# A change to a kernel

A Trainium2 kernel in raw Bass. Each change is traced through the code before it is run; then its result is given, and at the end why.

## The inputs

The reference program's inputs, by name, type and shape:

~~~text
x: float32 [64, 32, 256]
ctx_1024: float32 [64, 257, 256]
L0_xattn_Wk: float32 [256, 256]
L0_xattn_Wv: float32 [256, 256]
L0_xattn_bv: float32 [256]
L0_xattn_Wq: float32 [256, 256]
L0_xattn_bq: float32 [256]
L0_xattn_Wo: float32 [256, 256]
L0_xattn_bo: float32 [256]
L0_attn_w_qkv: float32 [256, 3072]
L0_attn_w_gate: float32 [256, 1024]
L0_attn_w_out: float32 [1024, 256]
L0_ffn_gate_w: float32 [8, 256]
L0_ffn_w1: float32 [8, 1024, 256]
L0_ffn_w2: float32 [8, 256, 1024]
L0_ffn_w3: float32 [8, 1024, 256]
~~~

## The kernel

This version passes the check below. Parts that the changes do not touch are left out, as marked.

~~~python
from contextlib import ExitStack
import numpy as np
import concourse.bass as bass
from concourse import mybir
F32 = mybir.dt.float32
F32R = mybir.dt.float32r
I32 = mybir.dt.int32
U32 = mybir.dt.uint32
ALU = mybir.AluOpType
ACT = mybir.ActivationFunctionType
AX = mybir.AxisListType
P = 128
B, T, D = 64, 32, 256
S = 257
DC = D // P
BT = P // T
NT = B // BT
KC = S // P
H, HD = 16, 64
HF = H * HD
FC = HF // P
E, HID = 8, 1024
HC = HID // P
TOP = 2
SLOT_TILES = (TOP * NT * P + E * (P - 1)) // P
SLOTS = SLOT_TILES * P
MAXT = NT
LN_EPS = 1e-5
DEN_EPS = 1e-6
C_ID = 0
C_MASK = C_ID + P
C_TWOS = C_MASK + T
C_LOW = C_TWOS + P
C_ONES = C_LOW + P
C_BATCH = C_ONES + P
C_IOTA = C_BATCH + BT
C_STEP = C_IOTA + E
C_TILE = C_STEP + MAXT
# ... lines 39 to 42 left out
C_END = C_EPS2 + 1
def constants():
    c = np.zeros((P, C_END), np.float32)
    p = np.arange(P)
    c[:, C_ID:C_ID + P] = p[:, None] == p[None, :]
    c[:, C_MASK:C_MASK + T] = p[:, None] % T <= np.arange(T)[None, :]
    c[:, C_TWOS:C_TWOS + P] = 2.0 * (p[:, None] // T == p[None, :] // T)
    c[:, C_LOW:C_LOW + P] = p[:, None] < p[None, :]
    c[:, C_ONES:C_ONES + P] = 1.0
    c[:, C_BATCH:C_BATCH + BT] = p[:, None] // T == np.arange(BT)[None, :]
    c[:, C_IOTA:C_IOTA + E] = np.arange(E)
    c[:, C_STEP:C_STEP + MAXT] = P * np.arange(MAXT)
    c[:, C_TILE:C_TILE + SLOT_TILES] = np.arange(SLOT_TILES)
    c[:, C_I128:C_I128 + P] = p[None, :]
    c[:, C_ID1:C_ID1 + NT] = p[:, None] + P * np.arange(NT)[None, :] + 1
    c[:, C_SPARE1] = p + NT * P + 1
    c[:, C_EPS2] = 2.0 * DEN_EPS
    return c
def wait(eng, sem, value):
    if isinstance(value, int) and value <= 0:
        return
    eng.wait_ge(sem, value)
def skewed(eng, step, first, lo, hi, last):
    for t in range(first, lo):
        step(t, t % 2)
    with eng.Fori(0, (hi - lo) // 2) as i:
        for u in range(2):
            step(lo + 2 * i + u, (lo + u) % 2)
    for t in range(hi, last):
        step(t, t % 2)
def valid(t, n):
    return not isinstance(t, int) or 0 <= t < n
def program(nc, a, out):
    with ExitStack() as ctx:
        build(nc, ctx, a, out)
def build(nc, ctx, a, out):
    BASE = 16512
    TOP_ADDR = 229344
    EXP_BYTES = 2 * DC * HID * 4
    W13_AT = TOP_ADDR - E * EXP_BYTES
    EARLY = 2
    LATE_AT = W13_AT + EARLY * EXP_BYTES
    slab = ctx.enter_context(nc.sbuf_tensor("slab", [P, (TOP_ADDR - BASE) // 4], F32))
    at = {"low": BASE, "late": LATE_AT}
    def place(name, shape, dtype=F32, where="low"):
        n = 4
        for d in shape[1:]:
            n *= d
        t = nc.alloc_sbuf_tensor_at(name, shape, dtype, offset=at[where])
        at[where] += (n + 31) // 32 * 32
        return t
# ... lines 94 to 97 left out
    half = place("half", [P, NT])
    sq = place("sq", [P, NT])
    eps = place("eps", [P, 1])
    tile_e = place("tile_e", [P, SLOT_TILES], I32)
    slot_row = place("slot_row", [P, SLOT_TILES], I32)
    slot_w = place("slot_w", [P, SLOT_TILES])
    experts_at = at["low"]
    x_all = place("x_all", [P, NT, D])
    gw = place("gw", [P, DC, E])
    w_out_hi = nc.alloc_sbuf_tensor_at("w_out_hi", [P, FC, D], F32R, offset=at["low"])
    w_out = place("w_out", [P, FC, D])
    shared = at["low"]
    w13 = nc.alloc_sbuf_tensor_at("w13", [P, E, 2, DC, HID], F32, offset=W13_AT)
    ident = con[:, C_ID:C_ID + P]
    ones = con[:, C_ONES:C_ONES + P]
    wa_hi = nc.alloc_sbuf_tensor_at("wa_hi", [P, DC, 4 * HF], F32R, offset=TOP_ADDR - 2 * DC * 4 * HF * 4)
    wa_lo = nc.alloc_sbuf_tensor_at("wa_lo", [P, DC, 4 * HF], F32R, offset=TOP_ADDR - DC * 4 * HF * 4)
    SW = 512
    NPIECE = DC * 4 * HF // SW
    assert NPIECE == NT
    wq = place("wq", [P, DC, D], where="late")
    wk = place("wk", [P, DC, D], where="late")
    wv = place("wv", [P, DC, D], where="late")
    wo = place("wo", [P, DC, D], where="late")
    stage = place("stage", [P, 2, SW], where="late")
# ... lines 123 to 146 left out
    zero = place("zero", [P, D])
    assert at["low"] <= W13_AT and at["late"] <= TOP_ADDR - 2 * DC * 4 * HF * 4, (at, W13_AT)
    at["low"], at["late"] = shared, LATE_AT
    att = place("att", [P, 2, FC, 2, T], where="late")
    den = place("den", [P, 2, FC * 2 * T], where="late")
# ... lines 152 to 160 left out
    v_sb = place("v_sb", [P, 2, HF])
    gol = nc.alloc_sbuf_tensor_at("gol", [P, 2, FC, 2 * P], F32R, offset=at["low"])
    goT = place("goT", [P, 2, FC, 2 * P])
    xn2 = place("xn2", [P, 2, D])
    assert at["low"] <= W13_AT, (at, W13_AT)
    PC = 1024
    at["low"] = experts_at + 10 * PC * 4
    at["late"] = LATE_AT
    xn3 = place("xn3", [P, NT, D], where="late")
    assert at["late"] <= LATE_AT + EXP_BYTES
    xT3 = place("xT3", [P, 2, DC, P])
    IN_SLOTS = 4
# ... lines 173 to 198 left out
    spare = place("spare", [P, SLOT_TILES])
    assert at["low"] <= W13_AT, (at, W13_AT)
    at["low"] = experts_at
    w_hi = place("w_hi", [P, 6, PC], F32R)
    w_lo = place("w_lo", [P, 6, PC], F32R)
    xs_sb = place("xs_sb", [P, D])
    xh = place("xh", [P, DC, P], F32R)
    xl = place("xl", [P, DC, P], F32R)
    h_sb = place("h_sb", [P, HID])
    hh = place("hh", [P, HC, P], F32R)
    hl = place("hl", [P, HC, P], F32R)
    w2_sb = place("w2_sb", [P, HC, D])
    y_sb = place("y_sb", [P, D])
    assert at["low"] <= W13_AT, (at, W13_AT)
    ps = ctx.enter_context(nc.psum_tensor("ps", [P, 8, 512], F32))
    xn_d = nc.dram_tensor("xn_d", ((NT + 1) * P, D), F32, kind="Internal").ap()
    def sem(name):
        return ctx.enter_context(nc.semaphore(name))
    l_con, l_wx, l_wo, l_z = (sem(n) for n in ("l_con", "l_wx", "l_wo", "l_z"))
    XQ = 4
    l_x = [sem(f"l_x{q}") for q in range(XQ)]
    l_stage = [sem("l_stage0"), sem("l_stage1")]
    l_ctxT = [sem("l_ctxT0"), sem("l_ctxT1")]
    l_ctxN = [sem("l_ctxN0"), sem("l_ctxN1")]
    l_w13 = sem("l_w13")
    s_st, s_var, s_part, s_sqrt, s_rstd, s_bvb, s_mm, s_ev, s_zero, s_split_hi, s_split_lo = (
        sem(n) for n in ("s_st", "s_var", "s_part", "s_sqrt", "s_rstd", "s_bvb", "s_mm", "s_ev", "s_zero", "s_split_hi", "s_split_lo"))
    (x_ln, x_tr, x_xnT, x_qk, x_qkT, x_sc, x_max, x_nmax, x_exp, x_plast, x_pt, x_pT, x_pv, x_norm, x_ct, x_cT,
     x_out, x_bias, x_x1, x_bn) = (sem("x_" + n) for n in (
         "ln", "tr", "xnT", "qk", "qkT", "sc", "max", "nmax", "exp", "plast", "pt", "pT", "pv", "norm", "ct", "cT",
         "out", "bias", "x1", "bn"))
    (a_ln, a_tr, a_hi, a_lo, a_qk, a_neg, a_e, a_qku, a_gt, a_gtu, a_v, a_vu, a_sc, a_att, a_den, a_de, a_rec, a_norm,
     a_num, a_o, a_y, a_x2, a_bn) = (sem("a_" + n) for n in (
         "ln", "tr", "hi", "lo", "qk", "neg", "e", "qk_used", "gate", "gate_used", "v", "v_used", "sc", "att", "den",
         "de", "rec", "norm", "num", "o", "y", "x2", "bn"))
    a_gh, a_gl, a_wh, a_wl, a_wr = (sem("a_" + n) for n in ("gate_hi", "gate_lo", "w_out_hi", "w_out_lo", "w_out_round"))
    g_ln, g_tr, g_xT, g_mm, g_sc, g_max, g_idx, r_step, r_d, r_e1, r_sum, r_in, r_tab, r_map, r_done = (
        sem(n) for n in ("g_ln", "g_tr", "g_xT", "g_mm", "g_sc", "g_max", "g_idx", "r_step", "r_d", "r_e1",
                         "r_sum", "r_in", "r_tab", "r_map", "r_done"))
    g_keep = sem("g_keep")
    o_init = sem("o_init")
    (f_xs, f_xtr, f_xh, f_xl, f_up, f_dn, f_uhi, f_ulo, f_dhi, f_dlo, f_silu, f_h, f_t, f_hh, f_hl, f_y,
     f_st) = (sem("f_" + n) for n in (
         "xs", "xtr", "xh", "xl", "up", "dn", "uhi", "ulo", "dhi", "dlo", "silu", "h", "t", "hh", "hl",
         "y", "st"))
    f_w2 = [sem("f_w2a"), sem("f_w2b")]
    block = ctx.enter_context(nc.Block())
    X_LO, X_HI = 4, 12
    @block.sync
    def _(sp):
        for buf, name in ((wq, "Wq"), (wk, "Wk"), (wv, "Wv"), (wo, "WoT")):
            sp.dma_start(buf[:, :, :], a[name].rearrange("(c p) n -> p c n", p=P)).then_inc(l_wx, 16)
        for buf, name in ((bqc, "bq"), (bvc, "bv"), (bor, "bo")):
            sp.dma_start(buf[:, :], a[name]).then_inc(l_wx, 16)
        sp.dma_start(con[:, :], a["con"]).then_inc(l_con, 16)
        for q in range(XQ):
            n = NT // XQ
            sp.dma_start(x_all[:, q * n:(q + 1) * n, :], a["x"][:, q * n:(q + 1) * n, :]).then_inc(l_x[q], 16)
        def load(t, p):
            if not valid(t, NT):
                return
            wait(sp, x_sc, t - 1)
            sp.dma_start(ctx_t[:, p, :, :, :].rearrange("p b c s -> p (b c s)"), a["ctxT"][t, :, :]).then_inc(l_ctxT[p], 16)
            wait(sp, x_pv, t - 1)
            sp.dma_start(ctx_n[:, p, :, :, :].rearrange("p b c d -> p (b c d)"), a["ctxN"][t, :, :]).then_inc(l_ctxN[p], 16)
            sp.dma_start(ctx_l[:, p, :], a["ctxL"][t, :, :]).then_inc(l_ctxN[p], 16)
            wait(sp, s_split_lo, t - 1)
            sp.dma_start(stage[:, p, :], a["w_a"][:, bass.ds(t * SW, SW)]).then_inc(l_stage[p], 16)
        for t in range(2):
            load(t, t)
        sp.dma_start(w_out[:, :, :], a["w_out"].rearrange("(c p) n -> p c n", p=P)).then_inc(l_wo, 16)
        sp.dma_start(gw[:, :, :], a["gate"].rearrange("(c p) n -> p c n", p=P)).then_inc(l_wo, 16)
        for t in range(2, X_LO):
            load(t, t % 2)
        with sp.Fori(0, (X_HI - X_LO) // 2) as i:
            for u in range(2):
                load(X_LO + 2 * i + u, u)
        for t in range(X_HI, NT):
            load(t, t % 2)
        def load_expert(e):
            sp.dma_start(w13[:, e, :, :, :].rearrange("p w c h -> p (w c h)"), a["w13"][e, :, :]).then_inc(l_w13, 16)
        for e in range(EARLY):
            load_expert(e)
        sp.wait_ge(a_v, 4 * NT // 2)
        for e in range(E // 2, E):
            load_expert(e)
        sp.wait_ge(a_num, NT // 2)
        sp.wait_ge(a_y, NT // 2)
        for e in range(EARLY + 1, E // 2):
            load_expert(e)
        sp.wait_ge(a_x2, NT // 2)
        sp.dma_start(out[0:NT * P, :].rearrange("(t p) d -> p t d", p=P), x_all[:, :, :]).then_inc(o_init, 16)
        for q in range(XQ):
            sp.wait_ge(g_ln, (q + 1) * NT // XQ)
            ts = slice(q * NT // XQ, (q + 1) * NT // XQ)
            sp.dma_start(xn_d[ts.start * P:ts.stop * P, :].rearrange("(t p) d -> p t d", p=P), xn3[:, ts, :]).then_inc(g_keep, 16)
        sp.wait_ge(g_keep, 16 * XQ)
        sp.wait_ge(g_tr, NT)
        load_expert(EARLY)
        def load_w2(t):
            e = sp.value_load(tile_e[0:1, bass.ds(t, 1)], min_val=0, max_val=E - 1)
            for c in range(2):
                wait(sp, f_dlo, 2 * (t - 1) + c + 1)
                sp.dma_start(w2_sb[:, c * HC // 2:(c + 1) * HC // 2, :].rearrange("p c d -> p (c d)"),
                             a["w2"][bass.ds(e, 1), :, c * HC // 2 * D:(c + 1) * HC // 2 * D].rearrange("e p n -> (e p) n")).then_inc(f_w2[c], 16)
        sp.wait_ge(r_done, 1)
        load_w2(0)
        with sp.Fori(1, SLOT_TILES) as t:
            load_w2(t)
        sp.wait_ge(f_st, 16 * SLOT_TILES)
    @block.gpsimd
    def _(pool):
        pool.memset(zero[:, :], 0.0).then_inc(s_zero, 1)
        pool.wait_ge(s_zero, 1)
        pool.dma_start(xn_d[NT * P:, :], zero[:, :]).then_inc(l_z, 16)
        pool.dma_start(out[NT * P:, :], zero[:, :]).then_inc(l_z, 16)
        pool.wait_ge(s_ev, 6)
        hi_all = wa_hi[:, :, :].rearrange("p c n -> p (c n)")
        lo_all = wa_lo[:, :, :].rearrange("p c n -> p (c n)")
        with pool.Fori(0, NT // 2) as i:
            for p in range(2):
                t = 2 * i + p
                pool.wait_ge(x_ln, t + 1)
                row = x_all[:, bass.ds(t, 1), :].rearrange("p a d -> p (a d)")
                pool.tensor_tensor(row, row, bias[:, :], ALU.add).then_inc(x_bias, 1)
                pool.wait_ge(l_stage[p], 16 * i + 16)
                pool.tensor_copy(hi_all[:, bass.ds(t * SW, SW)], stage[:, p, :]).then_inc(s_split_hi, 1)
                pool.wait_ge(s_split_hi, t + 1)
                pool.tensor_tensor(lo_all[:, bass.ds(t * SW, SW)], stage[:, p, :],
                                   hi_all[:, bass.ds(t * SW, SW)].bitcast(F32), ALU.subtract).then_inc(s_split_lo, 1)
        def gather(t):
            if not valid(t, SLOT_TILES):
                return
            wait(pool, f_xtr, t)
            pool.indirect_dma_start(xs_sb[:, :], None, xn_d, bass.IndirectOffsetOnAxis(slot_row[:, t:t + 1], 0)).then_inc(f_xs, 16)
        pool.wait_ge(l_z, 32)
        pool.wait_ge(o_init, 16)
        pool.wait_ge(r_done, 1)
        pool.wait_ge(g_keep, 16 * XQ)
        def scatter(t):
            if not valid(t, SLOT_TILES):
                return
            pool.wait_ge(f_y, t + 1)
            wait(pool, f_st, 16 * t)
            pool.indirect_dma_start(out, bass.IndirectOffsetOnAxis(slot_row[:, t:t + 1], 0), y_sb[:, :], None,
                                    compute_op=ALU.add).then_inc(f_st, 16)
        gather(0)
# ... lines 346 to 350 left out
    def _(pe):
        def mm3(dst, l_hi, l_lo, r_hi, r_lo, first, last):
            pe.matmul(dst, l_hi, r_hi, start=first, stop=False)
            pe.matmul(dst, l_hi, r_lo, start=False, stop=False)
            return pe.matmul(dst, l_lo, r_hi, start=False, stop=last)
# ... lines 356 to 377 left out
        def tr(t, p):
            if not valid(t, NT):
                return
            wait(pe, x_ln, t + 1)
            wait(pe, x_xnT, t)
            for dc in range(DC):
                m = pe.transpose(ps[:, 2, dc * P:(dc + 1) * P], xn[:, p, dc * P:(dc + 1) * P], ident)
            m.then_inc(x_tr, 1)
# ... lines 386 to 406 left out
        def p_tr(t, p):
            if not valid(t, NT):
                return
            wait(pe, x_plast, t + 1)
            wait(pe, x_pT, t)
            for kc in range(KC):
                pe.transpose(ps[:, 4, kc * P:(kc + 1) * P], prob[:, p, kc * P:(kc + 1) * P], ident)
            pe.transpose(ps[0:BT, 4, KC * P:(KC + 1) * P], p_last[:, p, :], ident).then_inc(x_pt, 1)
# ... lines 415 to 426 left out
        def c_tr(t, p):
            if not valid(t, NT):
                return
            wait(pe, x_norm, t + 1)
            wait(pe, x_cT, t)
            for dc in range(DC):
                m = pe.transpose(ps[:, 6, dc * P:(dc + 1) * P], cn[:, dc * P:(dc + 1) * P], ident)
            m.then_inc(x_ct, 1)
        def proj(t, p):
            if not valid(t, NT):
                return
            wait(pe, x_cT, t + 1)
            wait(pe, x_x1, t)
            for dc in range(DC):
                m = pe.matmul(ps[:, 7, 0:D], cT[:, dc, :], w_vo[:, dc, :], start=dc == 0, stop=dc == DC - 1)
            m.then_inc(x_out, 1)
        def xstep(t, p):
            scores(t, p)
            tr(t + 2, p)
            pv(t - 1, 1 - p)
            qk(t + 1, 1 - p)
            p_tr(t, p)
            c_tr(t - 1, 1 - p)
            proj(t - 2, p)
        skewed(pe, xstep, -2, X_LO, X_HI, NT + 2)
        NR = NT // 2
# ... lines 453 to 462 left out
        def across(bank, f):
            for half in range(2):
                cols = slice(f + half * P, f + (half + 1) * P)
                for dc in range(DC):
                    m = mm3(ps[:, bank, half * 2 * P:(half + 1) * 2 * P], wa_hi[:, dc, cols], wa_lo[:, dc, cols],
                            xT_hi[:, dc, :], xT_lo[:, dc, :], dc == 0, dc == DC - 1)
            return m
        def a_qks(r, ns):
            for n in ns:
                if n < 4:
                    wait(pe, a_vu, 4 * (r - 1) + n + 1)
                else:
                    wait(pe, a_qku, 8 * r + n - 3)
                across(n % 4, (n % 2) * HF + (n // 2) * 2 * P).then_inc(a_qk, 1)
        def a_gates(r):
            for n in range(4):
                wait(pe, a_qku, 8 * r + n + 5)
                across(n, 3 * HF + n * 2 * P).then_inc(a_gt, 1)
        def a_values(r):
            for n in range(4):
                s, j = n // 2, n % 2
                wait(pe, a_gtu, 4 * r + n + 1)
                f = 2 * HF + j * 512
                for dc in range(DC):
                    m = mm3(ps[:, n, :], xT_hi[:, dc, s * P:(s + 1) * P], xT_lo[:, dc, s * P:(s + 1) * P],
                            wa_hi[:, dc, f:f + 512], wa_lo[:, dc, f:f + 512], dc == 0, dc == DC - 1)
                m.then_inc(a_v, 1)
        def a_scores(r):
            wait(pe, a_qku, 8 * r + 8)
# ... lines 492 to 502 left out
        def a_dens(r):
            wait(pe, a_att, 2 * r + 2)
            for s in range(2):
                pe.matmul(ps[:, 4 + s, :], con[:, C_TWOS:C_TWOS + P], att[:, s, :, :, :].rearrange("p c h t -> p (c h t)"),
                          start=True, stop=True).then_inc(a_den, 1)
        def a_nums(r):
# ... lines 509 to 511 left out
            for s in range(2):
                for c in range(FC):
                    for h in range(2):
                        for b in range(BT):
                            rows = slice(b * T, (b + 1) * T)
                            m = pe.matmul(ps[h * HD:(h + 1) * HD, 4 + b, (2 * c + s) * T:(2 * c + s + 1) * T],
                                          v_sb[rows, s, (2 * c + h) * HD:(2 * c + h + 1) * HD], att[rows, s, c, h, :],
                                          start=True, stop=True, tile_position=(b * T, h * HD))
            m.then_inc(a_num, 1)
        def a_proj(r, u):
            wait(pe, a_gl, 4 * r + 4)
            wait(pe, a_wr, 4)
            for s in range(2):
                rows = slice(s * P, (s + 1) * P)
                for c in range(FC):
                    m = mm3(ps[:, 6, s * D:(s + 1) * D], goh[:, c, rows], gol[:, u, c, rows], w_out_hi[:, c, :], w_out_lo[:, c, :],
                            c == 0, c == FC - 1)
            m.then_inc(a_y, 1)
        def astep(r, u):
            now, before = valid(r, NR), valid(r - 1, NR)
            if now:
                wait(pe, a_lo, r + 1)
                a_qks(r, range(0, 2))
            if before:
                a_dens(r - 1)
            if now:
                a_qks(r, range(2, 8))
                a_gates(r)
            if before:
                a_nums(r - 1)
            if now:
                a_values(r)
            a_trs(r + 1)
            if before:
                a_proj(r - 1, 1 - u)
            if now:
                a_scores(r)
# ... lines 549 to 553 left out
        def gstep(t, p):
            if valid(t, NT):
                wait(pe, g_ln, t + 1)
                wait(pe, g_xT, t - 1)
                for dc in range(DC):
                    m = pe.transpose(ps[:, p, dc * P:(dc + 1) * P],
                                     xn3[:, t, dc * P:(dc + 1) * P], ident)
                m.then_inc(g_tr, 1)
            if valid(t - 1, NT):
                wait(pe, g_xT, t)
# ... lines 564 to 579 left out
        def xtr(t):
            if not valid(t, SLOT_TILES):
                return
            wait(pe, f_xs, 16 * (t + 1))
            wait(pe, f_xl, t)
            for dc in range(DC):
                m = pe.transpose(ps[:, 6, dc * P:(dc + 1) * P], xs_sb[:, dc * P:(dc + 1) * P], ident)
            m.then_inc(f_xtr, 1)
        def up(t):
# ... lines 589 to 591 left out
            for c in range(4):
                wait(pe, f_silu if c % 2 == 0 else f_h, 2 * t - 1 + c // 2)
                wait(pe, f_ulo, 4 * t + c + 1)
                for dc in range(DC):
                    cols = slice(dc * 512, (dc + 1) * 512)
# ... lines 597 to 613 left out
        def htr(t):
            if not valid(t, SLOT_TILES):
                return
            wait(pe, f_h, 2 * t + 2)
            wait(pe, f_hl, t)
            for c in range(HC):
                m = pe.transpose(ps[:, 4 + c // 4, (c % 4) * P:(c % 4 + 1) * P], h_sb[:, c * P:(c + 1) * P], ident)
            m.then_inc(f_t, 1)
        def fstep(t):
            up(t)
            xtr(t + 1)
            down(t - 1)
            htr(t)
# ... lines 627 to 634 left out
    def _(act):
        act.wait_ge(s_mm, 1)
        act.activation(m_qk[:, :, :], ps[:, 0, :].rearrange("p (c d) -> p c d", c=DC), ACT.Copy).then_inc(s_ev, 1)
        act.wait_ge(s_mm, 2)
        act.activation(c_qk[:, :], ps[:, 1, 0:DC], ACT.Copy).then_inc(s_ev, 1)
        act.wait_ge(s_mm, 3)
        act.activation(w_vo[:, :, :], ps[:, 2, :].rearrange("p (c d) -> p c d", c=DC), ACT.Copy).then_inc(s_ev, 1)
        act.wait_ge(s_mm, 4)
        act.activation(bias[:, :], ps[:, 3, 0:D], ACT.Copy).then_inc(s_ev, 3)
        def deviation(n):
            act.wait_ge(s_var, n + 1)
            act.activation(rstd[n][:, :], rstd[n][:, :], ACT.Sqrt, bias=eps[:, 0:1]).then_inc(s_sqrt, 1)
        deviation(0)
        def xT_ev(t, p):
            if not valid(t, NT):
                return
            wait(act, x_tr, t + 1)
            wait(act, x_qk, t - 1)
            act.activation(xnT[:, p, :, :], ps[:, 2, 0:D].rearrange("p (c d) -> p c d", c=DC), ACT.Copy).then_inc(x_xnT, 1)
        def qk_ev(t, p):
            if not valid(t, NT):
                return
            wait(act, x_qk, t + 1)
            wait(act, x_sc, t - 1)
            for dc in range(DC):
                m = act.activation(qkT[:, p, dc, :], ps[:, 3, dc * P:(dc + 1) * P], ACT.Identity, bias=c_qk[:, dc:dc + 1])
            m.then_inc(x_qkT, 1)
        def exp(t, p):
            if not valid(t, NT):
                return
            wait(act, x_nmax, t + 1)
            wait(act, x_pt, t - 1)
            act.activation(prob[:, p, 0:S], ps[:, p, 0:S], ACT.Exp, bias=nmx[:, p, :], scale=D ** -0.5,
                           accum_out=rs[:, p, :]).then_inc(x_exp, 1)
        def pT_ev(t, p):
            if not valid(t, NT):
                return
            wait(act, x_pt, t + 1)
            wait(act, x_pv, t - 1)
            act.activation(pT[:, p, :, :], ps[:, 4, 0:KC * P].rearrange("p (c d) -> p c d", c=KC), ACT.Copy)
            act.activation(pTl[:, p, :], ps[0:BT, 4, KC * P:(KC + 1) * P], ACT.Copy).then_inc(x_pT, 1)
        def cT_ev(t, p):
            if not valid(t, NT):
                return
            wait(act, x_ct, t + 1)
            wait(act, x_out, t)
            act.activation(cT[:, :, :], ps[:, 6, 0:D].rearrange("p (c d) -> p c d", c=DC), ACT.Copy).then_inc(x_cT, 1)
        def xstep(t, p):
            xT_ev(t + 2, p)
            exp(t, p)
            qk_ev(t + 1, 1 - p)
            pT_ev(t, p)
            cT_ev(t - 1, 1 - p)
        skewed(act, xstep, -2, X_LO, X_HI, NT + 1)
        deviation(1)
        NR = NT // 2
        def a_hi_ev(r):
            if not valid(r, NR):
                return
            wait(act, a_tr, r + 1)
            wait(act, a_v, 4 * r)
            act.activation(xT_hi[:, :, :], ps[:, 7, :].rearrange("p (c d) -> p c d", c=DC), ACT.Copy).then_inc(a_hi, 1)
        def elu_parts(r, ns):
            for n in ns:
# ... lines 699 to 704 left out
        def pair(t, n):
            return t[:, 2 * n:2 * n + 2, :].rearrange("p c n -> p (c n)")
        def w_out_round():
            act.wait_ge(l_wo, 32)
            for n in range(4):
                act.activation(pair(goh, n), pair(w_out, n), ACT.Copy).then_inc(a_wh, 1)
            for n in range(4):
                act.wait_ge(a_wl, n + 1)
                act.activation(pair(w_out_hi, n), pair(goh, n).bitcast(F32), ACT.Copy).then_inc(a_wr, 1)
        def gated_hi(r, u):
            wait(act, a_o, 4 * r + 4)
            wait(act, a_y, r)
            for n in range(4):
                act.activation(pair(goh, n), pair(goT[:, u, :, :], n), ACT.Copy).then_inc(a_gh, 1)
        def den_ev(r):
            for s in range(2):
                wait(act, a_den, 2 * r + s + 1)
                act.activation(den[:, s, :], ps[:, 4 + s, :], ACT.Identity, bias=con[:, C_EPS2:C_EPS2 + 1]).then_inc(a_de, 1)
        def astep(r, u):
            now, before = valid(r, NR), valid(r - 1, NR)
            if now:
                elu_parts(r, range(0, 2))
            if before:
                den_ev(r - 1)
            if now:
                elu_parts(r, range(2, 8))
                for n in range(4):
                    wait(act, a_gt, 4 * r + n + 1)
                    wait(act, a_y, r - 1)
                    act.activation(goT[:, u, 2 * n:2 * n + 2, :].rearrange("p c n -> p (c n)"), ps[:, n, :], ACT.Tanh,
                                   scale=0.5).then_inc(a_gtu, 1)
                if before:
                    gated_hi(r - 1, 1 - u)
                for n in range(4):
                    s, j = n // 2, n % 2
                    wait(act, a_v, 4 * r + n + 1)
                    wait(act, a_num, r)
                    act.activation(v_sb[:, s, j * 512:(j + 1) * 512], ps[:, n, :], ACT.Copy).then_inc(a_vu, 1)
            elif before:
                gated_hi(r - 1, 1 - u)
            a_hi_ev(r + 1)
            if r == 0:
                w_out_round()
        a_hi_ev(0)
        for r in range(NR + 1):
            astep(r, r % 2)
        deviation(2)
        def gstep(t, p):
            wait(act, g_tr, t + 1)
            wait(act, g_mm, t - 1)
            act.activation(xT3[:, p, :, :], ps[:, p, 0:D].rearrange("p (c d) -> p c d", c=DC), ACT.Copy).then_inc(g_xT, 1)
        skewed(act, gstep, 0, 4, NT, NT)
        act.wait_ge(r_d, 1)
        act.activation(e1[:, :], dv[:, :], ACT.Exp).then_inc(r_e1, 1)
        def up_hi(t, cs, e):
            if not valid(t, SLOT_TILES):
                return
            for c in cs:
                wait(act, f_up, 4 * (t - 1) + c + 1)
                act.activation(w_hi[:, c, :].rearrange("p (c n) -> p c n", c=DC),
                               w13[:, bass.ds(e, 1), c % 2, :, c // 2 * 512:(c // 2 + 1) * 512].rearrange("p a c n -> p (a c) n"),
                               ACT.Copy).then_inc(f_uhi, 1)
        def down_hi(t):
            if not valid(t, SLOT_TILES):
                return
            for c in range(2):
                wait(act, f_w2[c], 16 * (t + 1))
                wait(act, f_dn, 2 * (t - 1) + c + 1)
                src = w2_sb[:, c * HC // 2:(c + 1) * HC // 2, :].rearrange("p c d -> p (c d)")
                act.activation(w_hi[:, 4 + c, :], src, ACT.Copy).then_inc(f_dhi, 1)
        def silu(t, j):
            if not valid(t, SLOT_TILES):
                return
            wait(act, f_up, 4 * t + 2 * j + 1)
            wait(act, f_t, t)
            act.activation(h_sb[:, j * 512:(j + 1) * 512], ps[:, 2 * j, :], ACT.Silu).then_inc(f_silu, 1)
        def x_hi(t):
            if not valid(t, SLOT_TILES):
                return
            wait(act, f_xtr, t + 1)
            wait(act, f_up, 4 * t)
            act.activation(xh[:, :, :], ps[:, 6, 0:D].rearrange("p (c d) -> p c d", c=DC), ACT.Copy).then_inc(f_xh, 1)
        def y_ev(t):
            if not valid(t, SLOT_TILES):
                return
            wait(act, f_dn, 2 * t + 2)
            wait(act, f_st, 16 * t)
            act.activation(y_sb[:, :], ps[:, 7, 0:D], ACT.Identity, scale=slot_w[:, bass.ds(t, 1)]).then_inc(f_y, 1)
        def h_hi(t):
            if not valid(t, SLOT_TILES):
                return
            wait(act, f_t, t + 1)
            act.activation(hh[:, :, :], ps[:, 4:6, :].rearrange("p a (c d) -> p (a c) d", c=4), ACT.Copy).then_inc(f_hh, 1)
        def expert(t):
            return act.value_load(tile_e[0:1, bass.ds(t, 1)], min_val=0, max_val=E - 1) if valid(t, SLOT_TILES) else None
        def fstep(t):
            e = expert(t + 1)
            silu(t, 0)
            up_hi(t + 1, (0, 1), e)
            silu(t, 1)
            up_hi(t + 1, (2,), e)
            x_hi(t + 1)
            up_hi(t + 1, (3,), e)
            down_hi(t)
            y_ev(t - 1)
            h_hi(t)
        act.wait_ge(o_init, 16)
        act.wait_ge(r_map, 1)
        act.wait_ge(l_w13, 16 * E)
        up_hi(0, range(4), expert(0))
        x_hi(0)
        for t in range(2):
            fstep(t)
        with act.Fori(2, SLOT_TILES - 1) as t:
            fstep(t)
        for t in range(SLOT_TILES - 1, SLOT_TILES + 1):
            fstep(t)
    @block.vector
    def _(dve):
        def row(t):
            return x_all[:, bass.ds(t, 1), :].rearrange("p a d -> p (a d)")
        def stats_of(t, n, done):
            dve.bn_stats(bn6[n][:, bass.ds(t, 1), :].rearrange("p a d -> p (a d)"), row(t)).then_inc(done, 1)
        def variance(n, done):
            even, odd = (lambda k: bn6[n][:, :, k]), (lambda k: bn6[n][:, :, 3 + k])
            dve.wait_ge(done, NT)
            dve.tensor_tensor(mean[n][:, :], even(1), odd(1), ALU.add).then_inc(s_part, 1)
            dve.tensor_tensor(half[:, :], even(1), odd(1), ALU.subtract).then_inc(s_part, 1)
            dve.tensor_tensor(rstd[n][:, :], even(2), odd(2), ALU.add).then_inc(s_part, 1)
            dve.wait_ge(s_part, 7 * n + 3)
            dve.tensor_scalar(mean[n][:, :], mean[n][:, :], 0.5, None, ALU.mult).then_inc(s_part, 1)
            dve.tensor_scalar(half[:, :], half[:, :], 0.5, None, ALU.mult).then_inc(s_part, 1)
            dve.wait_ge(s_part, 7 * n + 5)
            dve.tensor_tensor(sq[:, :], half[:, :], half[:, :], ALU.mult).then_inc(s_part, 1)
            dve.tensor_scalar(rstd[n][:, :], rstd[n][:, :], 1.0 / D, None, ALU.mult).then_inc(s_part, 1)
            dve.wait_ge(s_part, 7 * n + 7)
            dve.tensor_tensor(rstd[n][:, :], rstd[n][:, :], sq[:, :], ALU.add).then_inc(s_var, 1)
            dve.wait_ge(s_sqrt, n + 1)
            dve.reciprocal(rstd[n][:, :], rstd[n][:, :]).then_inc(s_rstd, 1)
            dve.wait_ge(s_rstd, n + 1)
        def normed(dst, t, n, done):
            dve.tensor_scalar(dst, row(t), mean[n][:, bass.ds(t, 1)], rstd[n][:, bass.ds(t, 1)],
                              ALU.subtract, ALU.mult).then_inc(done, 1)
        dve.memset(eps[:, :], LN_EPS)
        for q in range(XQ):
# ... lines 850 to 854 left out
        for ec in range(DC):
            dve.tensor_scalar(bvb[:, ec, :], ones, bvc[:, ec:ec + 1], None, ALU.mult).then_inc(s_bvb, 1)
        variance(0, s_st)
        def ln(t, p):
            if not valid(t, NT):
                return
            wait(dve, x_tr, t - 1)
            normed(xn[:, p, :], t, 0, x_ln)
        def maxes(t, p):
            if not valid(t, NT):
                return
            wait(dve, x_sc, t + 1)
            dve.reduce_max(mx[:, p, :], ps[:, p, 0:S], AX.X).then_inc(x_max, 1)
            dve.wait_ge(x_max, t + 1)
            dve.tensor_scalar(nmx[:, p, :], mx[:, p, :], -(D ** -0.5), None, ALU.mult).then_inc(x_nmax, 1)
        def last_row(t, p):
            if not valid(t, NT):
                return
            wait(dve, x_exp, t + 1)
            dve.reciprocal(rrs[:, p, :], rs[:, p, :])
            dve.tensor_scalar(p_last[:, p, :], con[:, C_BATCH:C_BATCH + BT], prob[:, p, S - 1:S], None,
                              ALU.mult).then_inc(x_plast, 1)
        def norm(t, p):
            if not valid(t, NT):
                return
            wait(dve, x_pv, t + 1)
            wait(dve, x_plast, t + 1)
            wait(dve, x_ct, t)
            dve.tensor_scalar(cn[:, :], ps[:, 5, 0:D], rrs[:, p, :], None, ALU.mult).then_inc(x_norm, 1)
        def x1(t, p):
            if not valid(t, NT):
                return
            wait(dve, x_out, t + 1)
            wait(dve, x_bias, t + 1)
            dve.tensor_tensor(row(t), ps[:, 7, 0:D], row(t), ALU.add).then_inc(x_x1, 1)
# ... lines 890 to 901 left out
        NR = NT // 2
        def a_lns(r):
            if not valid(r, NR):
                return
            wait(dve, a_tr, r)
            for s in range(2):
                normed(xn2[:, s, :], 2 * r + s, 1, a_ln)
        def a_lo_ev(r):
            if not valid(r, NR):
                return
            wait(dve, a_hi, r + 1)
            dve.tensor_tensor(xT_lo[:, :, :], ps[:, 7, :].rearrange("p (c d) -> p c d", c=DC), xT_hi[:, :, :].bitcast(F32),
                              ALU.subtract).then_inc(a_lo, 1)
        def masks(r):
            mask = con[:, C_MASK:C_MASK + T].rearrange("p (a b t) -> p a b t", a=1, b=1).to_broadcast([P, 2, FC, T])
            wait(dve, a_sc, r + 1)
            for h in range(2):
                dve.tensor_tensor(att[:, :, :, h, :], ps[:, 4 + h, :].rearrange("p (s c t) -> p s c t", s=2, c=FC), mask,
                                  ALU.mult).then_inc(a_att, 1)
# ... lines 921 to 928 left out
        def recip(r, k):
            if not valid(r, NR):
                return
            s, half_ = k // 2, slice(k % 2 * 256, (k % 2 + 1) * 256)
            wait(dve, a_de, 2 * r + s + 1)
            dve.reciprocal(den[:, s, half_], den[:, s, half_]).then_inc(a_rec, 1)
        def norm_att(r):
            for s in range(2):
                wait(dve, a_rec, 4 * r + 2 * s + 2)
                a = att[:, s, :, :, :].rearrange("p c h t -> p (c h t)")
                dve.tensor_tensor(a, a, den[:, s, :], ALU.mult).then_inc(a_norm, 1)
        def gated(r, u):
            wait(dve, a_num, r + 1)
            for b in range(BT):
                g = goT[:, u, :, :].rearrange("p c (s b t) -> p (c s) b t", s=2, b=BT)[:, :, b, :]
                num = ps[:, 4 + b, :].rearrange("p (n t) -> p n t", t=T)
                dve.scalar_tensor_tensor(g, g, 1.0, num, ALU.add, ALU.mult).then_inc(a_o, 1)
        def pair(t, n):
            return t[:, 2 * n:2 * n + 2, :].rearrange("p c n -> p (c n)")
        def gated_lo(r, u):
            for n in range(4):
                wait(dve, a_gh, 4 * r + n + 1)
                dve.tensor_tensor(pair(gol[:, u, :, :], n), pair(goT[:, u, :, :], n), pair(goh, n).bitcast(F32), ALU.subtract).then_inc(a_gl, 1)
        def w_out_lows():
            for n in range(4):
                dve.wait_ge(a_wh, n + 1)
                dve.tensor_tensor(pair(w_out_lo, n), pair(w_out, n), pair(goh, n).bitcast(F32),
                                  ALU.subtract).then_inc(a_wl, 1)
        def x2(r):
            rows = x_all[:, bass.ds(2 * r, 2), :].rearrange("p a d -> p (a d)")
            wait(dve, a_y, r + 1)
            dve.tensor_tensor(rows, ps[:, 6, :], rows, ALU.add).then_inc(a_x2, 1)
        def astep(r, u):
            before = valid(r - 1, NR)
            if before:
                masks(r - 1)
            elu(r, 0)
            elu(r, 1)
            recip(r - 1, 0)
            elu(r, 2)
            recip(r - 1, 1)
            elu(r, 3)
            elu(r, 4)
            recip(r - 1, 2)
            elu(r, 5)
            elu(r, 6)
            recip(r - 1, 3)
            elu(r, 7)
            if before:
                norm_att(r - 1)
            a_lns(r + 1)
            if before:
                gated(r - 1, 1 - u)
                gated_lo(r - 1, 1 - u)
            a_lo_ev(r + 1)
            if r == 0:
                w_out_lows()
            if before:
                x2(r - 1)
                wait(dve, a_x2, r)
                for s in range(2):
                    stats_of(2 * (r - 1) + s, 2, a_bn)
        dve.wait_ge(s_split_lo, NPIECE)
        dve.wait_ge(l_z, 32)
        a_lns(0)
        a_lo_ev(0)
        for r in range(NR + 1):
            astep(r, r % 2)
        def up_lo(t, cs, e):
            if not valid(t, SLOT_TILES):
                return
            for c in cs:
                wait(dve, f_uhi, 4 * t + c + 1)
                dve.tensor_tensor(w_lo[:, c, :].rearrange("p (c n) -> p c n", c=DC),
                                  w13[:, bass.ds(e, 1), c % 2, :, c // 2 * 512:(c // 2 + 1) * 512].rearrange("p a c n -> p (a c) n"),
                                  w_hi[:, c, :].bitcast(F32).rearrange("p (c n) -> p c n", c=DC), ALU.subtract).then_inc(f_ulo, 1)
        def expert(t):
            return dve.value_load(tile_e[0:1, bass.ds(t, 1)], min_val=0, max_val=E - 1) if valid(t, SLOT_TILES) else None
        variance(2, a_bn)
        def g_lns(t, p):
            if not valid(t, NT):
                return
            normed(xn3[:, bass.ds(t, 1), :].rearrange("p a d -> p (a d)"), t, 2, g_ln)
        def pick(t, p):
            if not valid(t, NT):
                return
            wait(dve, g_mm, t + 1)
            dve.tensor_copy(sc[:, bass.ds(t, 1), :].rearrange("p a n -> p (a n)"), ps[:, 2 + p, 0:E]).then_inc(g_sc, 1)
        def gstep(t, p):
            g_lns(t + 2, p)
            pick(t, p)
# ... lines 1020 to 1028 left out
        def link(m):
            steps[0] += 1
            m.then_inc(r_step, 1)
            dve.wait_ge(r_step, steps[0])
        dve.tensor_tensor(dv[:, :], m8[:, :, 1], m8[:, :, 0], ALU.subtract).then_inc(r_d, 1)
        link(dve.tensor_copy(i8f[:, :, :], i8[:, :, :]))
        iota = con[:, C_IOTA:C_IOTA + E].rearrange("p (a e) -> p a e", a=1).to_broadcast([P, NT, E])
# ... lines 1036 to 1042 left out
        dve.wait_ge(r_e1, 1)
        link(dve.tensor_scalar(dv[:, :], e1[:, :], 1.0, None, ALU.add))
        link(dve.reciprocal(top_w[:, 0, :], dv[:, :]))
        link(dve.tensor_tensor(top_w[:, 1, :], e1[:, :], top_w[:, 0, :], ALU.mult))
# ... lines 1047 to 1065 left out
        link(dve.reduce_sum(tef[:, :], cmp2[:, :, :], AX.X))
        dve.tensor_scalar(tile_e[:, :], tef[:, :], float(E - 1), None, ALU.min).then_inc(r_map, 1)
        dve.wait_ge(r_map, 1)
        link(dve.tensor_tensor(slot[:, :, :], ps[:, 4, 0:NT * E].rearrange("p (t e) -> p t e", e=E), seen[:, 7:7 + NT, :], ALU.add))
        link(dve.scalar_tensor_tensor(slot[:, :, :], end[:, 3:3 + E].rearrange("p (a e) -> p a e", a=1).to_broadcast([P, NT, E]),
# ... lines 1071 to 1074 left out
        link(dve.tensor_copy(pos[:, :], posf[:, :]))
        dve.tensor_scalar(pos_tile[:, :], pos[:, :], P.bit_length() - 1, None, ALU.logical_shift_right).then_inc(r_step, 1)
        dve.tensor_scalar(pos_in[:, :], pos[:, :], P - 1, None, ALU.bitwise_and).then_inc(r_step, 1)
        steps[0] += 2
        dve.wait_ge(r_step, steps[0])
# ... lines 1080 to 1085 left out
        for k in range(TOP):
            half_ = slice(k * NT, (k + 1) * NT)
            dve.tensor_tensor(what[:, half_, 0, :], in_tile[:, half_, :],
                              con[:, C_ID1:C_ID1 + NT].rearrange("p (t a) -> p t a", a=1).to_broadcast([P, NT, SLOT_TILES]),
                              ALU.mult)
            dve.tensor_tensor(what[:, half_, 1, :], in_tile[:, half_, :],
                              top_w[:, k, :].rearrange("p (t a) -> p t a", a=1).to_broadcast([P, NT, SLOT_TILES]), ALU.mult)
        for q in range(TOP * NT // 4):
            wait(dve, r_tab, q - IN_SLOTS + 1)
            dve.tensor_tensor(in_slot[:, q % IN_SLOTS, :, :], con[:, C_I128:C_I128 + P].rearrange("p (a s) -> p a s", a=1).to_broadcast([P, 4, P]),
                              inf[:, 4 * q:4 * q + 4].rearrange("p (n a) -> p n a", a=1).to_broadcast([P, 4, P]),
                              ALU.is_equal).then_inc(r_in, 1)
        up_lo(0, range(4), expert(0))
        dve.wait_ge(r_tab, TOP * NT // 4)
        link(dve.tensor_scalar(spare[:, :], ps[:, 6, 0:SLOT_TILES], 0.0, con[:, C_SPARE1:C_SPARE1 + 1], ALU.is_equal, ALU.mult))
        link(dve.tensor_copy(slot_w[:, :], ps[:, 6, SLOT_TILES:2 * SLOT_TILES]))
        dve.scalar_tensor_tensor(slot_row[:, :], ps[:, 6, 0:SLOT_TILES], -1.0, spare[:, :], ALU.add, ALU.add).then_inc(r_done, 1)
        def down_lo(t):
            if not valid(t, SLOT_TILES):
                return
            for c in range(2):
                wait(dve, f_dhi, 2 * t + c + 1)
                src = w2_sb[:, c * HC // 2:(c + 1) * HC // 2, :].rearrange("p c d -> p (c d)")
                dve.tensor_tensor(w_lo[:, 4 + c, :], src, w_hi[:, 4 + c, :].bitcast(F32), ALU.subtract).then_inc(f_dlo, 1)
        def times(t, j):
            if not valid(t, SLOT_TILES):
                return
            wait(dve, f_up, 4 * t + 2 * j + 2)
            wait(dve, f_silu, 2 * t + j + 1)
            cols = slice(j * 512, (j + 1) * 512)
            dve.tensor_tensor(h_sb[:, cols], h_sb[:, cols], ps[:, 2 * j + 1, :], ALU.mult).then_inc(f_h, 1)
        def x_lo(t):
            if not valid(t, SLOT_TILES):
                return
            wait(dve, f_xh, t + 1)
            dve.tensor_tensor(xl[:, :, :], ps[:, 6, 0:D].rearrange("p (c d) -> p c d", c=DC), xh[:, :, :].bitcast(F32),
                              ALU.subtract).then_inc(f_xl, 1)
        def h_lo(t):
            if not valid(t, SLOT_TILES):
                return
            wait(dve, f_hh, t + 1)
            dve.tensor_tensor(hl[:, :, :], ps[:, 4:6, :].rearrange("p a (c d) -> p (a c) d", c=4), hh[:, :, :].bitcast(F32),
                              ALU.subtract).then_inc(f_hl, 1)
        def fstep(t):
            e = expert(t + 1)
            times(t, 0)
            up_lo(t + 1, (0, 1), e)
            times(t, 1)
            up_lo(t + 1, (2,), e)
            x_lo(t + 1)
            up_lo(t + 1, (3,), e)
            down_lo(t)
            h_lo(t)
        x_lo(0)
        for t in range(2):
            fstep(t)
        with dve.Fori(2, SLOT_TILES - 1) as t:
            fstep(t)
        for t in range(SLOT_TILES - 1, SLOT_TILES + 1):
            fstep(t)
def kernel(x, ctx_1024, L0_xattn_Wk, L0_xattn_Wv, L0_xattn_bv, L0_xattn_Wq, L0_xattn_bq, L0_xattn_Wo, L0_xattn_bo,
           L0_attn_w_qkv, L0_attn_w_gate, L0_attn_w_out, L0_ffn_gate_w, L0_ffn_w1, L0_ffn_w2, L0_ffn_w3):
    import concourse.bacc as bacc
    from concourse.bass_utils import run_bass_kernel_spmd
    ctx4 = np.asarray(ctx_1024).reshape(NT, BT, S, D)
    w1, w3, w2 = (np.asarray(w) for w in (L0_ffn_w1, L0_ffn_w3, L0_ffn_w2))
    arrays = {
        "con": constants(),
        "x": np.asarray(x).reshape(NT, P, D).transpose(1, 0, 2),
        "ctxT": ctx4.transpose(0, 3, 1, 2).reshape(NT, DC, P, BT, S).transpose(0, 2, 3, 1, 4).reshape(NT, P, BT * DC * S),
        "ctxN": ctx4[:, :, :KC * P].reshape(NT, BT, KC, P, D).transpose(0, 3, 1, 2, 4).reshape(NT, P, BT * KC * D),
        "ctxL": ctx4[:, :, S - 1],
        "Wq": np.asarray(L0_xattn_Wq), "Wk": np.asarray(L0_xattn_Wk), "Wv": np.asarray(L0_xattn_Wv),
        "WoT": np.asarray(L0_xattn_Wo).T,
        "bq": np.asarray(L0_xattn_bq).reshape(DC, P).T, "bv": np.asarray(L0_xattn_bv).reshape(DC, P).T,
        "bo": np.asarray(L0_xattn_bo).reshape(1, D),
        "w_a": np.concatenate([np.asarray(L0_attn_w_qkv), np.asarray(L0_attn_w_gate)], axis=1)
                 .reshape(DC, P, 4 * HF).transpose(1, 0, 2).reshape(P, DC * 4 * HF),
        "w_out": np.asarray(L0_attn_w_out),
        "gate": np.asarray(L0_ffn_gate_w).T,
        "w13": np.stack([w1, w3], axis=1).reshape(E, 2, HID, DC, P).transpose(0, 4, 1, 3, 2).reshape(E, P, 2 * DC * HID),
        "w2": w2.reshape(E, D, HC, P).transpose(0, 3, 2, 1).reshape(E, P, HC * D),
    }
    nc = bacc.Bacc("TRN2", target_bir_lowering=False, num_devices=1)
    ins, args = {}, {}
    for name, value in arrays.items():
        value = np.ascontiguousarray(value)
        ins[f"in_{name}"] = value
        args[name] = nc.dram_tensor(f"in_{name}", value.shape, F32, kind="ExternalInput").ap()
    out = nc.dram_tensor("out_x", ((NT + 1) * P, D), F32, kind="ExternalOutput").ap()
    program(nc, args, out)
    r = run_bass_kernel_spmd(nc, [ins], core_ids=[0])
    return r.results[0]["out_x"][:B * T].reshape(B, T, D)
~~~

## The check

Each version is built for the chip and then run in the instruction-level simulator with its race detector on. The run must end, and the outputs must be finite and agree with the reference within bounds. A version can fail by a data race, a semaphore race, a deadlock, NaN or inf, wrong values, a read of memory that it has not written, or a refusal by the build. The simulator fills memory that was never written with NaN and refuses most reads of bytes that still belong to an earlier tile.

## Change 1, to the kernel above

~~~diff
--- before.py
+++ after.py
@@ -107,7 +107,6 @@
     w_out_hi = nc.alloc_sbuf_tensor_at("w_out_hi", [P, FC, D], F32R, offset=at["low"])
     w_out = place("w_out", [P, FC, D])
     shared = at["low"]
-    w13 = nc.alloc_sbuf_tensor_at("w13", [P, E, 2, DC, HID], F32, offset=W13_AT)
     ident = con[:, C_ID:C_ID + P]
     ones = con[:, C_ONES:C_ONES + P]
     wa_hi = nc.alloc_sbuf_tensor_at("wa_hi", [P, DC, 4 * HF], F32R, offset=TOP_ADDR - 2 * DC * 4 * HF * 4)
@@ -209,6 +208,7 @@
     hl = place("hl", [P, HC, P], F32R)
     w2_sb = place("w2_sb", [P, HC, D])
     y_sb = place("y_sb", [P, D])
+    w13_sb = nc.alloc_sbuf_tensor_at("w13_sb", [P, 4, PC], F32, offset=LATE_AT + EXP_BYTES)
     assert at["low"] <= W13_AT, (at, W13_AT)
     ps = ctx.enter_context(nc.psum_tensor("ps", [P, 8, 512], F32))
     xn_d = nc.dram_tensor("xn_d", ((NT + 1) * P, D), F32, kind="Internal").ap()
@@ -220,7 +220,6 @@
     l_stage = [sem("l_stage0"), sem("l_stage1")]
     l_ctxT = [sem("l_ctxT0"), sem("l_ctxT1")]
     l_ctxN = [sem("l_ctxN0"), sem("l_ctxN1")]
-    l_w13 = sem("l_w13")
     s_st, s_var, s_part, s_sqrt, s_rstd, s_bvb, s_mm, s_ev, s_zero, s_split_hi, s_split_lo = (
         sem(n) for n in ("s_st", "s_var", "s_part", "s_sqrt", "s_rstd", "s_bvb", "s_mm", "s_ev", "s_zero", "s_split_hi", "s_split_lo"))
     (x_ln, x_tr, x_xnT, x_qk, x_qkT, x_sc, x_max, x_nmax, x_exp, x_plast, x_pt, x_pT, x_pv, x_norm, x_ct, x_cT,
@@ -242,6 +241,7 @@
          "xs", "xtr", "xh", "xl", "up", "dn", "uhi", "ulo", "dhi", "dlo", "silu", "h", "t", "hh", "hl",
          "y", "st"))
     f_w2 = [sem("f_w2a"), sem("f_w2b")]
+    f_w13 = [sem(f"f_w13_{c}") for c in range(4)]
     block = ctx.enter_context(nc.Block())
     X_LO, X_HI = 4, 12
     @block.sync
@@ -275,17 +275,6 @@
                 load(X_LO + 2 * i + u, u)
         for t in range(X_HI, NT):
             load(t, t % 2)
-        def load_expert(e):
-            sp.dma_start(w13[:, e, :, :, :].rearrange("p w c h -> p (w c h)"), a["w13"][e, :, :]).then_inc(l_w13, 16)
-        for e in range(EARLY):
-            load_expert(e)
-        sp.wait_ge(a_v, 4 * NT // 2)
-        for e in range(E // 2, E):
-            load_expert(e)
-        sp.wait_ge(a_num, NT // 2)
-        sp.wait_ge(a_y, NT // 2)
-        for e in range(EARLY + 1, E // 2):
-            load_expert(e)
         sp.wait_ge(a_x2, NT // 2)
         sp.dma_start(out[0:NT * P, :].rearrange("(t p) d -> p t d", p=P), x_all[:, :, :]).then_inc(o_init, 16)
         for q in range(XQ):
@@ -293,17 +282,23 @@
             ts = slice(q * NT // XQ, (q + 1) * NT // XQ)
             sp.dma_start(xn_d[ts.start * P:ts.stop * P, :].rearrange("(t p) d -> p t d", p=P), xn3[:, ts, :]).then_inc(g_keep, 16)
         sp.wait_ge(g_keep, 16 * XQ)
-        sp.wait_ge(g_tr, NT)
-        load_expert(EARLY)
+        def load_w13(t):
+            e = sp.value_load(tile_e[0:1, bass.ds(t, 1)], min_val=0, max_val=E - 1)
+            for c in range(4):
+                wait(sp, f_ulo, 4 * (t - 1) + c + 1)
+                sp.dma_start(w13_sb[:, c, :], a["w13"][bass.ds(e, 1), :, c * PC:(c + 1) * PC].rearrange("e p n -> (e p) n")).then_inc(f_w13[c], 16)
         def load_w2(t):
             e = sp.value_load(tile_e[0:1, bass.ds(t, 1)], min_val=0, max_val=E - 1)
             for c in range(2):
                 wait(sp, f_dlo, 2 * (t - 1) + c + 1)
                 sp.dma_start(w2_sb[:, c * HC // 2:(c + 1) * HC // 2, :].rearrange("p c d -> p (c d)"),
                              a["w2"][bass.ds(e, 1), :, c * HC // 2 * D:(c + 1) * HC // 2 * D].rearrange("e p n -> (e p) n")).then_inc(f_w2[c], 16)
-        sp.wait_ge(r_done, 1)
+        sp.wait_ge(r_map, 1)
+        sp.wait_ge(a_y, NT // 2)
+        load_w13(0)
         load_w2(0)
         with sp.Fori(1, SLOT_TILES) as t:
+            load_w13(t)
             load_w2(t)
         sp.wait_ge(f_st, 16 * SLOT_TILES)
     @block.gpsimd
@@ -756,14 +751,13 @@
         skewed(act, gstep, 0, 4, NT, NT)
         act.wait_ge(r_d, 1)
         act.activation(e1[:, :], dv[:, :], ACT.Exp).then_inc(r_e1, 1)
-        def up_hi(t, cs, e):
+        def up_hi(t, cs):
             if not valid(t, SLOT_TILES):
                 return
             for c in cs:
+                wait(act, f_w13[c], 16 * (t + 1))
                 wait(act, f_up, 4 * (t - 1) + c + 1)
-                act.activation(w_hi[:, c, :].rearrange("p (c n) -> p c n", c=DC),
-                               w13[:, bass.ds(e, 1), c % 2, :, c // 2 * 512:(c // 2 + 1) * 512].rearrange("p a c n -> p (a c) n"),
-                               ACT.Copy).then_inc(f_uhi, 1)
+                act.activation(w_hi[:, c, :], w13_sb[:, c, :], ACT.Copy).then_inc(f_uhi, 1)
         def down_hi(t):
             if not valid(t, SLOT_TILES):
                 return
@@ -795,23 +789,19 @@
                 return
             wait(act, f_t, t + 1)
             act.activation(hh[:, :, :], ps[:, 4:6, :].rearrange("p a (c d) -> p (a c) d", c=4), ACT.Copy).then_inc(f_hh, 1)
-        def expert(t):
-            return act.value_load(tile_e[0:1, bass.ds(t, 1)], min_val=0, max_val=E - 1) if valid(t, SLOT_TILES) else None
         def fstep(t):
-            e = expert(t + 1)
             silu(t, 0)
-            up_hi(t + 1, (0, 1), e)
+            up_hi(t + 1, (0, 1))
             silu(t, 1)
-            up_hi(t + 1, (2,), e)
+            up_hi(t + 1, (2,))
             x_hi(t + 1)
-            up_hi(t + 1, (3,), e)
+            up_hi(t + 1, (3,))
             down_hi(t)
             y_ev(t - 1)
             h_hi(t)
         act.wait_ge(o_init, 16)
         act.wait_ge(r_map, 1)
-        act.wait_ge(l_w13, 16 * E)
-        up_hi(0, range(4), expert(0))
+        up_hi(0, range(4))
         x_hi(0)
         for t in range(2):
             fstep(t)
@@ -994,16 +984,12 @@
         a_lo_ev(0)
         for r in range(NR + 1):
             astep(r, r % 2)
-        def up_lo(t, cs, e):
+        def up_lo(t, cs):
             if not valid(t, SLOT_TILES):
                 return
             for c in cs:
                 wait(dve, f_uhi, 4 * t + c + 1)
-                dve.tensor_tensor(w_lo[:, c, :].rearrange("p (c n) -> p c n", c=DC),
-                                  w13[:, bass.ds(e, 1), c % 2, :, c // 2 * 512:(c // 2 + 1) * 512].rearrange("p a c n -> p (a c) n"),
-                                  w_hi[:, c, :].bitcast(F32).rearrange("p (c n) -> p c n", c=DC), ALU.subtract).then_inc(f_ulo, 1)
-        def expert(t):
-            return dve.value_load(tile_e[0:1, bass.ds(t, 1)], min_val=0, max_val=E - 1) if valid(t, SLOT_TILES) else None
+                dve.tensor_tensor(w_lo[:, c, :], w13_sb[:, c, :], w_hi[:, c, :].bitcast(F32), ALU.subtract).then_inc(f_ulo, 1)
         variance(2, a_bn)
         def g_lns(t, p):
             if not valid(t, NT):
@@ -1095,7 +1081,7 @@
             dve.tensor_tensor(in_slot[:, q % IN_SLOTS, :, :], con[:, C_I128:C_I128 + P].rearrange("p (a s) -> p a s", a=1).to_broadcast([P, 4, P]),
                               inf[:, 4 * q:4 * q + 4].rearrange("p (n a) -> p n a", a=1).to_broadcast([P, 4, P]),
                               ALU.is_equal).then_inc(r_in, 1)
-        up_lo(0, range(4), expert(0))
+        up_lo(0, range(4))
         dve.wait_ge(r_tab, TOP * NT // 4)
         link(dve.tensor_scalar(spare[:, :], ps[:, 6, 0:SLOT_TILES], 0.0, con[:, C_SPARE1:C_SPARE1 + 1], ALU.is_equal, ALU.mult))
         link(dve.tensor_copy(slot_w[:, :], ps[:, 6, SLOT_TILES:2 * SLOT_TILES]))
@@ -1127,13 +1113,12 @@
             dve.tensor_tensor(hl[:, :, :], ps[:, 4:6, :].rearrange("p a (c d) -> p (a c) d", c=4), hh[:, :, :].bitcast(F32),
                               ALU.subtract).then_inc(f_hl, 1)
         def fstep(t):
-            e = expert(t + 1)
             times(t, 0)
-            up_lo(t + 1, (0, 1), e)
+            up_lo(t + 1, (0, 1))
             times(t, 1)
-            up_lo(t + 1, (2,), e)
+            up_lo(t + 1, (2,))
             x_lo(t + 1)
-            up_lo(t + 1, (3,), e)
+            up_lo(t + 1, (3,))
             down_lo(t)
             h_lo(t)
         x_lo(0)
@@ -1163,7 +1148,7 @@
                  .reshape(DC, P, 4 * HF).transpose(1, 0, 2).reshape(P, DC * 4 * HF),
         "w_out": np.asarray(L0_attn_w_out),
         "gate": np.asarray(L0_ffn_gate_w).T,
-        "w13": np.stack([w1, w3], axis=1).reshape(E, 2, HID, DC, P).transpose(0, 4, 1, 3, 2).reshape(E, P, 2 * DC * HID),
+        "w13": np.stack([w1, w3], axis=1).reshape(E, 2, 2, HID // 2, DC, P).transpose(0, 5, 2, 1, 4, 3).reshape(E, P, 2 * DC * HID),
         "w2": w2.reshape(E, D, HC, P).transpose(0, 3, 2, 1).reshape(E, P, HC * D),
     }
     nc = bacc.Bacc("TRN2", target_bir_lowering=False, num_devices=1)
~~~

### Trace

1. Hunks in order.
- The `w13` tensor (8 experts from `W13_AT`) goes.
- `w13_sb` [P, 4, PC] F32 is placed at `LATE_AT + EXP_BYTES`.
- `l_w13` goes; `f_w13[0..3]` come.
- SP: `load_expert` and its calls go, with the waits `a_v` 32, `a_num` 8, `a_y` 8 and `g_tr` NT. `load_w13(t)` is added. `sp.wait_ge(r_done, 1)` becomes waits on `r_map` 1 and `a_y` 8, ahead of `load_w13(0)` and `load_w2(0)`. The loop issues both loads.
- ACT: `up_hi` reads `w13_sb`, waiting on `f_w13[c]`; `expert` and the `l_w13` wait go.
- DVE: `up_lo` reads `w13_sb`; `expert` goes.
- Host: `w13` is laid out in another order.

2. Where does `w13_sb` lie? EXP_BYTES = 2·2·1024·4 = 16384. W13_AT = 229344 − 131072 = 98272 and LATE_AT = 131040. `w13_sb` covers 147424 to 163808. `wa_hi` starts at 229344 − 65536 = 163808, so the two touch without overlap. `xn3` is 16·256·4 = 16384 bytes from 131040 and ends at 147424. Both borders are exact.

3. Who used those bytes earlier? Late-placed cross-attention and attention buffers may have. SP waits `a_y` 8. The last `a_proj` waits `a_gl`, which follows `gated`, which waits `a_num`. That covers the dropped `a_num` wait. `r_map` comes from DVE after `variance(2, a_bn)`, so also after the attention work of DVE. The old code put expert 3 at this same address after similar waits. The removed `g_tr` wait guarded `xn3` against expert 2, and nothing is now loaded over `xn3`.

4. Does the host order match? The reshape gives (E, w, half, 512, DC, P), and transpose (0,5,2,1,4,3) gives (E, P, half, w, DC, 512). Chunk c = 2·half + w, as the old indices `c % 2` and `c // 2` had it. Inside a chunk, `dc*512` columns are what `up` slices as `cols`. Each chunk is 2·512 = 1024 = PC elements. Values agree.

5. Can the loads lock up? For t=0 the `f_ulo` values are −3..0 and the `f_dlo` values −1 and 0, all skipped. For t=1, `load_w13` waits `f_ulo` 1..4, met by `up_lo(0)`. `load_w2(1)` waits `f_dlo` 1 and 2, given by `down_lo(0)` in `fstep(0)`, after `up_lo(1)`, whose data is already requested. `load_w13(2)` comes behind that, and `up_hi(2)` is needed only in `fstep(1)`. At t=20: `f_ulo` 77..80, `f_dlo` 39, 40, the same pattern. The last, t=38, waits `f_ulo` 149..152 and `f_dlo` 75, 76. SLOT_TILES = 5112 // 128 = 39. No cycle appears in the printed lines.

6. Are the new semaphores and the single buffer sound? `f_w13[c]` reaches 16(t+1) from one DMA per chunk and trip. The next DMA on it waits `f_ulo` 4(t−1)+c+1, after the DVE read, itself after `f_uhi`, itself after ACT waited for the whole increment. Two DMAs never share one semaphore in flight, the hazard the Trainium skill's DMA page warns of. Both readers have finished before the overwrite. DVE's own read needs no direct `f_w13` wait, because `f_uhi` carries the order.

7. Operands: ACT Copy F32 to F32R in SBUF as before; DVE subtracts with two SBUF inputs and all partitions from 0. The DMA slice has the form `load_w2` uses. `tile_e` is written by the instruction that increments `r_map`, so the SP `value_load` after `r_map` reads finished data.

8. `load_w2(0)` also follows `r_map` now, not `r_done`. Its waits on `f_dlo` are skipped at t=0, so both halves of `w2_sb` are written as soon as SP passes `r_map`, `a_y` and its earlier waits. Whose bytes are those? From `experts_at`: `w_hi` 24576, `w_lo` 24576, `xs_sb`, `xh`, `xl` 1024 each, `h_sb`, `hh`, `hl` 4096 each. `w2_sb` therefore covers offsets 64512 to 72704.

9. Where do the routing buffers lie? They start at `experts_at + 10 * PC * 4` = 40960, which reserves only `w_hi` and four chunks of `w_lo`. `xT3` takes 2048, to 43008. The placements after it are partly left out, but the uses give sizes: `in_slot` [4, 4, 128] 8192 bytes; `what` [32, 2, 39] 9984; `in_tile` [32, 39] 4992; `cmp2` [39, 8] about 1248; `sc`, `m8`, `i8`, `i8f`, `slot` 512 each, 2560 in all. The sum is 43008 + 8192 + 9984 + 4992 + 1248 + 2560 = 69984, with `seen`, `pos`, `inf`, `top_w` and others still to add. It passes 64512, so routing buffers share the bytes of `w2_sb`. `spare` is the last placed, near the upper end. The exact member under each byte depends on the omitted order.

10. Are the shared buffers dead after `r_map`? On DVE, after `dve.wait_ge(r_map, 1)`, come `slot`, `pos`, `in_tile`, `what`, the eight `in_slot` writes with PE reading them (`r_tab`), `spare`, and only then `.then_inc(r_done, 1)`. Could the small early buffers alone fill the 8192-byte window? The live ones, `what`, `in_slot` and `in_tile`, total 23168 bytes. The routing span past `xT3` up to 64512 is 21504 bytes, which cannot hold them all, so at least one reaches past 64512, and `spare` lies beyond too unless the total passes 72704, which would still leave the window full of routing data.

11. Does another wait hold SP back? `g_keep`, `g_ln` and `a_y` are all met before `r_map`. The four `load_w13(0)` DMAs carry no wait on anything later, and issuing them is no order with DVE. Thus DMA writes into `w2_sb` are unordered with DVE writes and DVE or PE reads of routing tables between `r_map` and `r_done`. The old `r_done` wait was the sole line closing that.

12. Other early writes: `up_hi(0)` and `up_lo(0)` fill only the reserved 40960 bytes. `down_lo(0)` is behind `r_tab` on DVE. The gather still waits `r_done`. These stay ordered.

13. Weighing: placement, host order, counts and buffer reuse of `w13_sb` hold. The fault is `load_w2(0)`, released at `r_map` into bytes where routing data is still live. It exists on every schedule as missing order; wrong or NaN tables would be a consequence seen later. The forecast is a data race in SBUF.

Verdict before the run: it fails with a data race (chance of passing: 7 in 100).

### Result

The version read memory that it had not written, or went out of bounds.

~~~text
RuntimeError: Attempt to read data for sbuf tensor in_slot_144 (id: 102) accessed memory that's potentially conflicting with
  - w2_sb_154 (line 91, 
~~~

## Trying a fix

Steps 8 to 11 found it: `load_w2(0)` writes `w2_sb_154` before `r_done`, under a read of `in_slot_144` (id 102). The message is cut after line 91. The repair restores the `r_done` wait between the loads: earlier, it would block `load_w13(0)`, which DVE needs before `r_done`.

~~~diff
--- before.py
+++ after.py
@@ -297,4 +297,5 @@
         sp.wait_ge(a_y, NT // 2)
         load_w13(0)
+        sp.wait_ge(r_done, 1)
         load_w2(0)
         with sp.Fori(1, SLOT_TILES) as t:
~~~

`r_done` follows the last DVE use of the routing tables and, through `r_tab`, the reads by PE, so no routing data is live when `w2_sb` is written. The new risk is a deadlock: DVE runs `up_lo(0)` before `r_done`, and that needs all four `f_w13` loads. SP issues them before the new wait, so no cycle forms. A clash of `w13_sb` with a left-out late buffer could still show, but the earlier waits make it unlikely. Chance of passing: 91 in 100.

The patched version passed the check.

The run confirms that `r_done` ahead of `load_w2(0)` is enough and that the order locks nothing; it was not run on a chip. The patch cures the fault. `load_w13(0)` stays early; the early start of `load_w2(0)` is given up, which the kernel before the change did not have either. That `r_tab` covers the reads by PE rests on left-out lines, though the pass agrees. No other printed place needs mending.

## Why change 1 failed

The deciding rule is from the code and the Trainium skill's overview page: engines run unsynchronized, and only semaphores order them. `r_map` says that `tile_e` is written, and nothing about the table rounds that follow it on DVE. Before the change, `sp.wait_ge(r_done, 1)` stood ahead of `load_w2(0)` and protected the tables.

A chip has the same missing order (not run). A DMA that lands between the write of a table and its read would give wrong slots or weights; where a table is written after the DMA has landed, the bytes of `w2_sb` would be spoiled instead.

The trace in hindsight. The cause in steps 8 to 11 is right; step 13 named the wrong first report: "The forecast is a data race in SBUF." It assumed that missing order between a DMA write and a table read is reported as a race. The check also refuses a read of bytes that belong to another tensor, and that refusal came first. The overlap of steps 8 to 10 and the stated check made a refused read a serious rival.

Step 10 is also looser than it sounds. If all three are placed in the low area after `xT3`, which rests on left-out lines, the figures 23168 and 21504 show that at least one of `what`, `in_slot` and `in_tile` reaches past 64512. They do not show which one, nor that it starts below 72704. Its clause that a larger total "would still leave the window full of routing data" does not prove that data live. The message settles it for `in_slot`.

Step 11 also says that `g_keep` is met before `r_map`. No printed line orders the DMAs that raise `g_keep` before `r_map`; SP only waits for both. The missing order is the same, since `g_keep` does not depend on the `in_slot` rounds either.

Step 5 holds, and the patched version, which adds one wait between the two loads, ran to its end. Steps 2 and 4 hold as well.

To carry over. When a wait is moved earlier to release a new load, check every other load behind that wait against the buffers sharing its bytes. Where the sharing is between differently named tensors, weigh the checker's refusal of a conflicting read beside a race report.
